# A change to a kernel

A Trainium2 kernel in raw Bass. Each change is traced through the code before it is run; then its result is given, and at the end why.

## The inputs

The reference program's inputs, by name, type and shape:

~~~text
x: float32 [2, 1024, 256]
ctx_1024: float32 [2, 77, 256]
g_xattn: float32 [1]
g_ffn: float32 [1]
L0_xattn_Wq: float32 [256, 256]
L0_xattn_bq: float32 [256]
L0_xattn_Wk: float32 [256, 256]
L0_xattn_bk: float32 [256]
L0_xattn_Wv: float32 [256, 256]
L0_xattn_bv: float32 [256]
L0_ffn_gamma: float32 [256]
L0_ffn_beta: float32 [256]
L0_ffn_router_w: float32 [8, 256]
L0_ffn_W1: float32 [8, 256, 1024]
L0_ffn_W2: float32 [8, 1024, 256]
~~~

## The kernel

This version passes the check below. Parts that the changes do not touch are left out, as marked.

~~~python
from contextlib import ExitStack
import concourse.bass as bass
from concourse import mybir
ALU = mybir.AluOpType
ACT = mybir.ActivationFunctionType
AX = mybir.AxisListType
F32, F16, BF16, I32 = mybir.dt.float32, mybir.dt.float16, mybir.dt.bfloat16, mybir.dt.int32
P = 128
B, S, D = 2, 1024, 256
C = 77
KD = D // P
NT = B * S // P
G = 4
NG = NT // G
E, H = 8, 1024
HC = H // P
CX = C + E
TOP = 2
PAIRS = TOP * NT
GAP = 3
BY_PE = 2
ACT_LANES = 4
OWN = GAP * E
OVER = max(min((TOP * B * S - m * (GAP * P + 1 - P)) // P, m * (B * S // P - GAP)) for m in range(1, E + 1))
TILES = OWN + OVER
EPS = 1e-5
TEMP = 1.5
BETA = 1.0 / D ** 0.5
FILL = [[], [1], [], [], []]
FILL_UPPER = [[1], [2], [], [3], []]
ROUTING_UPPER = []
LATE_LOWER = [[2], [3], [4], [5], [6], [7], [8], [9], [], [10], [11], [], [12], [13], [], [14], [15]]
LATE_UPPER = [[n for n in ns if n not in ROUTING_UPPER + sum(FILL_UPPER, [])] for ns in LATE_LOWER]
W_SCALE, X_SCALE, H_SCALE = 64.0, 16.0, 16.0
CHUNK = KD * H
NW = 2 * E
AHEAD = 3
PEELED = len(LATE_LOWER)
WARM = [12, 2, 8, 12, 4]
UNUSED = TOP * B * S
SURE = 37
BODY = 6
ORDER = list(range(OWN - 6)) + [OWN]
for n in range(6):
    ORDER += [OWN - 6 + n, OWN + 1 + 2 * n, OWN + 2 + 2 * n]
assert len(ORDER) == SURE and sorted(ORDER) == list(range(SURE))
ORDER += range(SURE, TILES)
FIRST_OVER = ORDER.index(OWN)
def own_expert(j):
    return ORDER[j] // GAP if ORDER[j] < OWN else None
def over_no(j):
    return ORDER[j] - OWN
def just_added(j):
    i = j - 1
    while i > 0 and own_expert(i) is not None and own_expert(i) == own_expert(i - 1):
        i -= 1
    return range(i, j)
def gated_attention_moe(nc, x, ctx, g_x, g_f, wq, bq, wk, bk, wv, bv, gamma, beta, router, w1, w2, out):
    with ExitStack() as stack:
        def sb(name, shape, dt=F32):
            return stack.enter_context(nc.sbuf_tensor(name, shape, dt))
        def sem(name):
            return stack.enter_context(nc.semaphore(name))
        u_rows = nc.dram_tensor("u_rows", [B * S, D], F32, kind="Internal").ap()
        z_rows = nc.dram_tensor("z_rows", [B * S + GAP * P, D], F32, kind="Internal").ap()
        w_rows = nc.dram_tensor("w_rows", [UNUSED + GAP * P, 1], F32, kind="Internal").ap()
        ps = stack.enter_context(nc.psum_tensor("ps", [P, 8, 512], F32))
        w = sb("w", [P, AHEAD * CHUNK + NW * 2 * CHUNK], F16)
        w_hi, w_lo = w[:, 0:NW * 2 * CHUNK], w[:, AHEAD * CHUNK:]
        def raw(n):
            return w_lo[:, n * 2 * CHUNK:(n + 1) * 2 * CHUNK].bitcast(F32)
        def half(which, n):
            return which[:, n * 2 * CHUNK:n * 2 * CHUNK + CHUNK]
        never_loaded = w[:, CHUNK:2 * CHUNK].bitcast(F32)
        setup = sb("setup", [P, 3072])
        xs = sb("xs", [P, NT, D])
        arena = sb("arena", [P, 7168])
        def view(start, cols, dt=F32):
            return arena[:, start:start + cols].bitcast(dt) if dt != F32 else arena[:, start:start + cols]
# ... lines 80 to 101 left out
        dstf = view(5780, TILES)
# ... lines 103 to 106 left out
        unused_row = view(6850, -(-TILES // GAP) * GAP)
        zeros = view(7112, GAP)
        pair, src, dst = view(6960, TILES, I32), view(7010, TILES, I32), view(7060, TILES, I32)
        ug = setup[:, 0:4 * D].rearrange("p (s d) -> p s d", s=4)
        gb_row = setup[:, 1024:1024 + 2 * D]
# ... lines 112 to 115 left out
        xh, xl = x_halves[:, :, 0:KD], x_halves[:, :, KD:2 * KD]
        hh = view(1792, 3 * H // 2, F16).rearrange("p (s h) -> p s h", s=3)
        hl = view(3328, 3 * H // 2, F16).rearrange("p (s h) -> p s h", s=3)
        ys = view(4864, 3 * D).rearrange("p (s d) -> p s d", s=3)
        w1_here = xs[:].rearrange("p t d -> p (t d)").bitcast(F16).rearrange("p (b c n) -> p b c n", b=2, c=2)
        ident = sb("ident", [P, P])
        before = sb("before", [P, P], BF16)
        ones_b = sb("ones_b", [P, P], BF16)
        ones_f = sb("ones_f", [P, P])
        lane_no = never_loaded[:, 896:896 + P]
        choice_lane = sb("choice_lane", [P, TOP])
        expert_no = sb("expert_no", [P, G, E])
        ttile_no = sb("ttile_no", [P, NT])
        first_no = sb("first_no", [P, E])
        expo = sb("expo", [P, G])
        vectors = sb("vectors", [P, D + 2 + B * CX])
        bv_sb, g_sb = vectors[:, 0:D], vectors[:, D:D + 2]
        s_bias = vectors[:, D + 2:].rearrange("p (b c) -> p b c", b=B)
        tg = sb("tg", [P, 2])
        cols = sb("cols", [P, KD, 12])
        v_sb = sb("v_sb", [P, B * D])
        gk = sb("gk", [P, KD, B, CX])
        rg = sb("rg", [P, KD, E])
        rgc = gk[:, :, 0, C:CX]
        r_bias = sb("r_bias", [P, E])
# ... lines 141 to 145 left out
        def score_bank(g):
            return ps[:, 2 + 4 * (g % 2), 0:G * CX].rearrange("p (i c) -> p i c", i=G)
# ... lines 148 to 160 left out
        lg = sb("lg", [P, 2, G, E])
        top = sb("top", [P, NT, E])
        top_no = sb("top_no", [P, NT, E], mybir.dt.uint32)
        sel = sb("sel", [P, TOP, NT, E])
        none = sb("none", [P, E], BF16)
        sel_sum = sb("sel_sum", [P, NT * E], BF16)
        edge = sb("edge", [P, E + 1])
        ecnt = sb("ecnt", [P, 4, E])
        ecnt_i = sb("ecnt_i", [P, 2, E], I32)
        slot_w = sb("slot_w", [P, 3])
        etab = sb("etab", [1, TILES + 1], I32)
        smx = never_loaded[:, 864:864 + 2 * NT].rearrange("p (n t) -> p n t", n=2)
        wts = never_loaded[:, 832:832 + TOP * NT].rearrange("p (k t) -> p k t", k=TOP)
        x_in = [sem(f"x_in{g}") for g in range(NG)]
        rows_in, wq_in, wk_in, wv_in, vectors_in = (sem(n) for n in ("rows_in", "wq_in", "wk_in", "wv_in", "vectors_in"))
        x_biased = sem("x_biased")
        w_in = [sem(f"w_in{n}") for n in range(NW)]
        const_made, const_chain, edge_made, pad_written = (
            sem(n) for n in ("const_made", "const_chain", "edge_made", "pad_written"))
        w_hi_made, w_lo_made = sem("w_hi_made"), sem("w_lo_made")
        setup_pe, setup_copied, vectors_made = sem("setup_pe"), sem("setup_copied"), sem("vectors_made")
        ident_made, gates_made, gb16_made = sem("ident_made"), sem("gates_made"), sem("gb16_made")
        stats1, pow1, xn_made = sem("stats1"), sem("pow1"), sem("xn_made")
        x_turned, xT_made = sem("x_turned"), sem("xT_made")
        scored, centred, exped = sem("scored"), sem("centred"), sem("exped")
# ... lines 186 to 195 left out
        lanes_off, act_lanes = sem("lanes_off"), sem("act_lanes")
        at_tile_made, lanes_made, etab_made, codes_made = (
            sem(n) for n in ("at_tile_made", "lanes_made", "etab_made", "codes_made"))
        dve_step = sem("dve_step")
        gathered = [sem(f"gathered{s}") for s in range(4)]
        scattered = [sem(f"scattered{s}") for s in range(3)]
        uT_ready, xf_made, xh_made, x_ready = sem("uT_ready"), sem("xf_made"), sem("xh_made"), sem("x_ready")
        xg_made, xr_made, upper_rows, rows_split, gb_spread, gb_made = (
            sem(n) for n in ("xg_made", "xr_made", "upper_rows", "rows_split", "gb_spread", "gb_made"))
        rows_turned = [sem(f"rows_turned{s}") for s in range(3)]
        h_ready, silu_done = sem("h_ready"), sem("silu_done")
        hh_made, split_done = sem("hh_made"), sem("split_done")
        y_ready, y_out = sem("y_ready"), sem("y_out")
        z_written, weights_made, w_written, dst_made, out_written = (
            sem(n) for n in ("z_written", "weights_made", "w_written", "dst_made", "out_written"))
        weighed = [sem(f"weighed{s}") for s in range(3)]
        w1_in = [sem(f"w1_in{b}") for b in range(2)]
        N_ROWS, N_VECTORS = 6, 3
        N_CONST = 10
        x_view = x.rearrange("b (p i) d -> b p i d", p=P)
        u_view = u_rows.rearrange("(p t) d -> p t d", p=P)
        def group(ap, g):
            return ap[g // 2, :, G * (g % 2):G * (g % 2) + G, :]
        def weight_source(n):
            e = n // 2
            if n % 2 == 0:
                return w1[e].rearrange("(k p) n -> p k n", p=P)
            return w2[e].rearrange("(c p) n -> p c n", p=P)
        def run_tiles(eng, engine, step, drain, more=None):
            for j in range(SURE):
                step(j, j % BODY, j // 3)
            drain(SURE)
            eng.wait_ge(etab_made, 1)
            with eng.If(tiles_used(engine) > SURE):
                if more:
                    more()
                for j in range(SURE, TILES):
                    step(j, j % BODY, j // 3)
                drain(TILES)
        def tiles_used(engine):
            return nc.values_load(etab[0:1, TILES:TILES + 1], engines=(engine,), min_val=0, max_val=TILES,
                                  skip_runtime_bounds_check_because="a count of tiles, which the shapes bound")
        def turned_before(j):
            return sum(1 for i in range(BY_PE, j + 1) if i % 3 == j % 3)
        def late(which, j):
            return which[j] if isinstance(j, int) and j < PEELED else []
        block = stack.enter_context(nc.Block())
        @block.sync
        def _(sp):
            def load_x(g):
                sp.dma_start(xs[:, G * g:G * g + G, :], group(x_view, g)).then_inc(x_in[g], 16)
            load_x(0)
            for w_sb, w, landed in ((wk_sb, wk, wk_in), (wq_sb, wq, wq_in), (wv_sb, wv, wv_in)):
                sp.dma_start(w_sb, w.rearrange("(k p) n -> p k n", p=P)).then_inc(landed, 16)
            load_x(1)
            for g in range(2, NG):
                load_x(g)
            def load_weights(n):
                shape = "p (k n) -> p k n"
                sp.dma_start(raw(n).rearrange(shape, k=KD if n % 2 == 0 else HC), weight_source(n)).then_inc(w_in[n], 16)
            for n in range(NW):
                load_weights(n)
            def turn(j):
                sp.wait_ge(rows_split, j - BY_PE + 1)
                if j >= 3:
                    sp.wait_ge(h_ready, 2 * (j - 2))
                sp.dma_start_transpose(out=x_halves[:, j % 3], in_=halves[:, j % 2]).then_inc(rows_turned[j % 3], 16)
            for j in range(BY_PE, SURE + 2):
                turn(j)
            sp.wait_ge(etab_made, 1)
            with sp.If(tiles_used(mybir.EngineType.SP) > SURE):
                for j in range(SURE + 2, TILES):
                    turn(j)
            def added(n):
                sp.wait_ge(scattered[(n - 1) % 3], 16 * ((n - 1) // 3 + 1))
            sp.wait_ge(etab_made, 1)
            with sp.If(tiles_used(mybir.EngineType.SP) > SURE):
                added(TILES)
            with sp.Else():
                added(SURE)
            sp.dma_start(out.rearrange("b (p i) d -> p b (i d)", p=P),
                         z_rows[0:B * S].rearrange("(p b i) d -> p b (i d)", p=P, b=B)).then_inc(out_written, 16)
            sp.wait_ge(out_written, 16)
        @block.gpsimd
        def _(pool):
            pool.memset(ident[:], 0.0).then_inc(const_chain, 1)
            pool.wait_ge(const_chain, 1)
            pool.affine_select(out=ident[:], in_=ident[:], compare_op=ALU.not_equal, fill=1.0, base=0,
                               pattern=[[-1, P]], channel_multiplier=1).then_inc(ident_made, 1)
            pool.memset(vectors[:], 0.0).then_inc(vectors_made, 1)
            pool.memset(ones_b[:], 1.0).then_inc(warm_made, 1)
            pool.wait_ge(vectors_made, 1)
            pool.dma_start(bv_sb[0:1], bv.unsqueeze(0)).then_inc(vectors_in, 16)
            pool.dma_start(g_sb[0:1, 0:1], g_x.unsqueeze(0)).then_inc(vectors_in, 16)
            pool.dma_start(g_sb[0:1, 1:2], g_f.unsqueeze(0)).then_inc(vectors_in, 16)
            pool.memset(expo[:], -0.5).then_inc(const_made, 1)
            pool.memset(ones_f[:], 1.0).then_inc(const_made, 1)
            pool.wait_ge(const_made, 1)
            def power_x(g):
                pool.wait_ge(stats1, g + 1)
                pool.tensor_tensor(rstd1[:, g % 2], var1[:, g % 2], expo[:], ALU.pow).then_inc(pow1, 1)
                if g >= 2:
                    pool.wait_ge(pow1, g + 1)
                    pool.tensor_tensor(x_bias[:, g % 2], x_bias[:, g % 2], rstd1[:, g % 2], ALU.mult).then_inc(x_biased, 1)
            def power_x2(g):
# ... lines 301 to 310 left out
                pool.wait_ge(res_gated, g + 1)
                pool.tensor_tensor(res_scale[:, 1, g], res_scale[:, 0, g], ones_f[:, 0:G], ALU.add).then_inc(res_coded, 1)
                pool.tensor_tensor(res_scale[:, 2, g], res_scale[:, 0, g], less_mean[:, g], ALU.mult).then_inc(res_coded, 1)
            power_x(0)
            power_x(1)
            pool.memset(edge[:, 0:1], float(P * GAP * (E - 1))).then_inc(edge_made, 1)
            pool.memset(none[:], 0.0).then_inc(none_made, 1)
            pool.memset(zeros, 0.0).then_inc(edge_made, 1)
            pool.wait_ge(edge_made, 2)
            pool.dma_start(w_rows[UNUSED:UNUSED + GAP * P].rearrange("(p i) o -> p (i o)", p=P),
                           zeros).then_inc(pad_written, 16)
            pool.memset(before[:], 1.0).then_inc(const_chain, 1)
            pool.wait_ge(const_chain, 2)
            pool.affine_select(out=before[:], in_=before[:], compare_op=ALU.is_gt, fill=0.0, base=0,
                               pattern=[[1, P]], channel_multiplier=-1).then_inc(const_made, 1)
            def numbers(ap, pattern, base, channel):
                pool.iota(ap, pattern=pattern, base=base, channel_multiplier=channel,
                          allow_small_or_imprecise_dtypes=True).then_inc(const_made, 1)
            numbers(lane_no, [[1, P]], 0, 0)
            numbers(tile_no, [[1, TILES]], 0, 0)
            numbers(first_no[:], [[GAP, E]], -GAP * (E - 1), 0)
            numbers(choice_lane[:], [[NT * P, TOP]], NT, NT)
            numbers(ttile_no[:], [[1, NT]], 0, 0)
            numbers(expert_no[:], [[0, G], [1, E]], 0, 0)
            numbers(unused_row, [[0, -(-TILES // GAP)], [P, GAP]], UNUSED + NT, 1)
            for t in range(NG):
                if t == 0:
                    power_x(2)
                    power_x(3)
                power_x2(t)
            for k in range(TOP):
                pool.wait_ge(at_tile_made, k + 1)
                pool.tensor_tensor(coded[:, k, :, 1], at_tile[:, k],
                                   ttile_no[:].unsqueeze(2).to_broadcast([P, NT, TILES]), ALU.mult).then_inc(codes_made, 1)
            def gather(j):
                col = ORDER[min(j, TILES - 1)]
                pool.indirect_dma_start(out=ug[:, j % 4], out_offset=None, in_=u_rows,
                                        in_offset=bass.IndirectOffsetOnAxis(ap=src[:, col:col + 1], axis=0)
                                        ).then_inc(gathered[j % 4], 16)
            for g in range(NG):
                pool.wait_ge(u_written[g], 16)
            pool.wait_ge(index_made, 1)
            for j in range(4):
                gather(j)
            def weigh(j):
                pool.indirect_dma_start(out=slot_w[:, j % 3:j % 3 + 1], out_offset=None, in_=w_rows,
                                        in_offset=bass.IndirectOffsetOnAxis(ap=pair[:, ORDER[j]:ORDER[j] + 1], axis=0)
                                        ).then_inc(weighed[j % 3], 16)
            pool.wait_ge(uT_ready, 1)
            gather(4)
            pool.wait_ge(pad_written, 16)
            pool.wait_ge(w_written, 16)
            for j in range(3):
                weigh(j)
            pool.wait_ge(z_written, 48)
            pool.wait_ge(dst_made, 1)
            def add_rows(j):
                pool.wait_ge(y_out, j + 1)
                for i in just_added(j) if j > 0 and (own_expert(j) is None or own_expert(j) != own_expert(j - 1)) else ():
                    pool.wait_ge(scattered[i % 3], 16 * (i // 3 + 1))
                pool.indirect_dma_start(out=z_rows, out_offset=bass.IndirectOffsetOnAxis(ap=dst[:, ORDER[j]:ORDER[j] + 1], axis=0),
                                        in_=ys[:, j % 3], in_offset=None, bounds_check=B * S - 1, oob_is_err=False, compute_op=ALU.add).then_inc(scattered[j % 3], 16)
            def rows_of(j):
                if j - 4 < BY_PE:
                    pool.wait_ge(uT_ready, j - 3)
                else:
                    pool.wait_ge(rows_split, j - 3 - BY_PE)
                gather(j)
            for j in (5, 6):
                rows_of(j)
            for j in range(SURE):
                if j + 7 <= SURE + 1:
                    rows_of(j + 7)
                add_rows(j)
                if j + 3 < SURE:
                    weigh(j + 3)
            pool.wait_ge(etab_made, 1)
            with pool.If(tiles_used(mybir.EngineType.Pool) > SURE):
                for j in range(SURE + 2, SURE + 6):
                    rows_of(j)
                for j in range(SURE, SURE + 3):
                    weigh(j)
                for j in range(SURE, TILES):
# ... lines 394 to 396 left out
                    if j + 3 < TILES:
                        weigh(j + 3)
                pool.wait_ge(scattered[(TILES - 1) % 3], 16 * ((TILES - 1) // 3 + 1))
            with pool.Else():
                pool.wait_ge(scattered[(SURE - 1) % 3], 16 * ((SURE - 1) // 3 + 1))
                for j in range(SURE, SURE + 2):
                    pool.wait_ge(gathered[j % 4], 16 * (j // 4 + 1))
        @block.scalar
        def _(act):
            def upper(n):
                act.wait_ge(w_in[n], 16)
                if n >= 2:
                    act.wait_ge(w_lo_made, n - 1)
                act.activation(half(w_hi, n), raw(n), ACT.Copy, scale=W_SCALE).then_inc(w_hi_made, 1)
            def copy(to, of):
                act.activation(to, of, ACT.Copy).then_inc(setup_copied, 1)
            def turned_x(g):
                act.wait_ge(x_turned, g + 1)
                for k in range(KD):
                    act.activation(xT[:, k], ps[:, k], ACT.Copy).then_inc(xT_made, 1)
            def load_rows(to, of):
                act.dma_start(to, of).then_inc(rows_in, 16)
# ... lines 419 to 428 left out
            for k in range(KD):
                act.activation(rg[:, k], cols[:, k, 4:12], ACT.Copy, scale=cols[:, k, 2:3]).then_inc(setup_copied, 1)
            act.wait_ge(setup_pe, 2)
            copy(wqT, ps[:, 4].rearrange("p (m d) -> p m d", m=KD))
# ... lines 433 to 442 left out
            copy(r_bias[:], ps[:, 7, 200:208])
            act.activation(gb16[:], cols[:, :, 2:4], ACT.Copy, scale=X_SCALE).then_inc(gb16_made, 1)
            def norm_x(g):
                act.wait_ge(x_biased, g - 1)
                act.wait_ge(x_turned, g - 1)
                for i in range(G):
                    ins = act.activation(xn[g % 2][:, i], xs[:, G * g + i], ACT.Identity, bias=x_bias[:, g % 2, i:i + 1],
                                         scale=rstd1[:, g % 2, i:i + 1])
                ins.then_inc(xn_made, 1)
            def norm_u(g):
                act.wait_ge(pow2, g + 1)
                if g >= 2:
                    act.wait_ge(u_written[g - 2], 16)
                for i in range(G):
                    ins = act.activation(ub[:, g % 2, i], xs[:, G * g + i], ACT.Identity, bias=u_bias[:, g, i:i + 1],
                                         scale=rstd2[:, 0, g, i:i + 1])
                ins.then_inc(u_made, 1)
            def store_u(g):
                act.wait_ge(u_made, g + 1)
                act.dma_start(u_view[:, G * g:G * g + G, :], ub[:, g % 2]).then_inc(u_written[g], 16)
            def exponentials(g):
                act.wait_ge(centred, g + 1)
                for i in range(G):
                    ins = act.activation(pr[:, g % 2, i], score_bank(g)[:, i, 0:C], ACT.Exp, scale=BETA,
                                         bias=small[:, 0, i:i + 1], accum_out=den[:, g % 2, i:i + 1])
                ins.then_inc(exped, 1)
# ... lines 469 to 474 left out
            for t in range(NG):
                act.wait_ge(p_turned, t + 1)
                act.activation(pT[0:C], ps[0:C, 3], ACT.Copy).then_inc(pT_made, 1)
                if t == 0:
                    act.wait_ge(setup_pe, 6)
# ... lines 480 to 496 left out
                for n in FILL_UPPER[t][:1] if t == 3 else ():
                    upper(n)
                if t >= 1:
                    norm_u(t - 1)
                    store_u(t - 1)
                for n in FILL_UPPER[t] if t < 3 else ():
                    upper(n)
            def residual(g):
                act.wait_ge(res_coded, 2 * g + 2)
                for t in range(G * g, G * g + G):
                    act.activation(xs[:, t], xs[:, t], ACT.Identity, bias=res_scale[:, 2, g, t % G:t % G + 1],
                                   scale=res_scale[:, 1, g, t % G:t % G + 1]).then_inc(res_made, 1)
            def write_z(part):
                act.wait_ge(res_made, part.stop)
                act.dma_start(z_rows[0:B * S].rearrange("(p t) d -> p t d", p=P)[:, part], xs[:, part]).then_inc(z_written, 16)
            act.wait_ge(gb_spread, 1)
            act.activation(gb_row, ps[:, 3], ACT.Copy, scale=X_SCALE).then_inc(gb_made, 1)
            half_nt = slice(0, NT // 2), slice(NT // 2, NT)
            residual(0)
            residual(1)
            norm_u(NG - 1)
            store_u(NG - 1)
            write_z(half_nt[0])
            residual(2)
            residual(3)
            write_z(half_nt[1])
            act.dma_start(z_rows[B * S:B * S + GAP * P].rearrange("(p t) d -> p t d", p=P), xs[:, 0:GAP]).then_inc(z_written, 16)
            for k in range(TOP):
                act.wait_ge(at_tile_made, k + 1)
                act.activation(coded[:, k, :, 0], at_tile[:, k], ACT.Copy, scale=choice_lane[:, k:k + 1]).then_inc(lanes_made, 1)
            act.wait_ge(u_written[NG - 1], 16)
            for n in range(PAIRS - ACT_LANES, PAIRS):
                act.activation(lane_off[:, n - PAIRS + ACT_LANES], lane_no, ACT.Abs, scale=-1.0,
                               bias=slot[:, 2, n:n + 1]).then_inc(lanes_off, 1)
            act.wait_ge(lanes_off, ACT_LANES)
            act.activation(at_lane[:, PAIRS - ACT_LANES:PAIRS], lane_off, ACT.Relu, scale=-1.0,
                           bias=ones_f[:, 0:1]).then_inc(act_lanes, 1)
            for n in ROUTING_UPPER:
                upper(n)
            act.wait_ge(w_centred, 1)
            act.activation(top[:], top[:], ACT.Exp, scale=1.0 / TEMP).then_inc(w_exped, 1)
            def place(j):
                return nc.values_load(etab[0:1, bass.ds(j, 1)] if not isinstance(j, int) else etab[0:1, j:j + 1],
                                      engines=(mybir.EngineType.Activation,), min_val=0, max_val=(E - 1) * 4 * CHUNK,
                                      skip_runtime_bounds_check_because="the table's entries are clamped to the experts")
            def fetch(n):
                if n == 0:
                    act.wait_ge(w_lo_made, NW - 1)
                at = place(OWN + n)
                act.dma_start(w1_here[:, n % 2, 0], w_hi[:, bass.ds(at, CHUNK)]).then_inc(w1_in[n % 2], 16)
                act.dma_start(w1_here[:, n % 2, 1], w_lo[:, bass.ds(at, CHUNK)]).then_inc(w1_in[n % 2], 16)
            def step(j, phase, turn):
                s = phase % 3
# ... lines 550 to 555 left out
                for half in range(2):
                    act.wait_ge(silu_done, j * 2 + (half + 1))
                    if not isinstance(j, int) or j > 2:
                        act.wait_ge(y_ready, j - 2)
                    act.activation(hh[:, s, 512 * half:512 * half + 512], ps[:, 2 + half], ACT.Copy,
                                   scale=H_SCALE).then_inc(hh_made, 1)
                if j == FIRST_OVER - 2:
                    fetch(0)
                    fetch(1)
                if own_expert(j) is None and over_no(j) + 2 < (SURE if j < SURE else TILES) - OWN:
                    fetch(over_no(j) + 2)
                for n in late(LATE_UPPER, j + 1):
                    upper(n)
            act.activation(small[:, 0, 0:1], edge[:, 0:1], ACT.Silu)
            act.wait_ge(weights_made, 1)
            act.dma_start(w_rows[0:UNUSED].rearrange("(k p t) o -> p k (t o)", k=TOP, p=P), wts[:]).then_inc(w_written, 16)
            act.wait_ge(etab_made, 1)
            act.wait_ge(z_written, 48)
            def drain(n):
                pass
            def more():
                for n in (SURE - OWN, SURE - OWN + 1):
                    fetch(n)
            run_tiles(act, mybir.EngineType.Activation, step, drain, more)
        @block.vector
        def _(dve):
            steps = [0]
            def link(ins):
                steps[0] += 1
                ins.then_inc(dve_step, 1)
                dve.wait_ge(dve_step, steps[0])
            def lower(n):
                dve.wait_ge(w_hi_made, n + 1)
                dve.scalar_tensor_tensor(out=half(w_lo, n), in0=raw(n), scalar=W_SCALE, in1=half(w_hi, n),
                                         op0=ALU.mult, op1=ALU.subtract).then_inc(w_lo_made, 1)
            def moments(g, which):
                for i in range(G):
                    ins = dve.bn_stats(stats[:, i], xs[:, G * g + i])
                link(ins)
                for i in range(G):
                    ins = dve.bn_aggr(mv[:, which, g % 2, i], stats[:, i])
                link(ins)
            def variance_x(g):
                dve.wait_ge(x_in[g], 16)
                moments(g, 0)
                dve.tensor_scalar(x_bias[:, g % 2], mv[:, 0, g % 2, :, 0], -1.0, None, ALU.mult)
                dve.tensor_scalar(var1[:, g % 2], mv[:, 0, g % 2, :, 1], EPS, None, ALU.add).then_inc(stats1, 1)
            def norm_x(g):
                if g == 1:
                    dve.wait_ge(setup_pe, 3)
                dve.wait_ge(pow1, g + 1)
                for i in range(G):
                    ins = dve.tensor_scalar(xn[g % 2][:, i], xs[:, G * g + i], mv[:, 0, g % 2, i, 0:1],
                                            rstd1[:, g % 2, i:i + 1], ALU.subtract, ALU.mult)
                ins.then_inc(xn_made, 1)
            def spread_x(g):
                dve.wait_ge(pow1, g + 1)
                link(dve.tensor_tensor(sd1[:, g % 2], var1[:, g % 2], rstd1[:, g % 2], ALU.mult))
            def centre(g):
                dve.wait_ge(scored, g + 1)
                scores = score_bank(g)
                if g >= 2:
                    spread_x(g)
                link(dve.tensor_reduce(small[:, 1], scores[:, :, 0:C], AX.X, ALU.max))
                link(dve.tensor_tensor(lg_x[:, g % 3], scores[:, :, C:CX], sd1[:, g % 2].unsqueeze(2).to_broadcast([P, G, E]),
                                       ALU.mult))
                dve.tensor_scalar(small[:, 0], small[:, 1], -BETA, None, ALU.mult).then_inc(centred, 1)
            def attend(g):
                dve.wait_ge(exped, g + 1)
# ... lines 625 to 638 left out
                dve.tensor_scalar(less_mean[:, g], mean, -1.0, None, ALU.mult)
                dve.tensor_scalar(var2[:, 1, g], var, EPS, None, ALU.add).then_inc(stats2, 1)
                dve.wait_ge(logits_done, g + 1)
                dve.tensor_tensor(lg[:, g % 2], ps[:, 7, 400:400 + G * E].rearrange("p (i e) -> p i e", i=G),
                                  gate[:, g % 2].unsqueeze(2).to_broadcast([P, G, E]), ALU.mult).then_inc(u_logits_read, 1)
            def logits(g):
                dve.wait_ge(u_logits_read, g + 1)
                link(dve.tensor_tensor(lg[:, g % 2], lg[:, g % 2], lg_x[:, g % 3], ALU.add))
                dve.wait_ge(pow2, g + 1)
                link(dve.tensor_tensor(lg[:, g % 2], lg[:, g % 2], rstd2[:, 0, g].unsqueeze(2).to_broadcast([P, G, E]), ALU.mult))
                link(dve.tensor_tensor(lg[:, g % 2], lg[:, g % 2], r_bias[:].unsqueeze(1).to_broadcast([P, G, E]), ALU.add))
            def choose(g):
# ... lines 651 to 661 left out
                dve.tensor_tensor(sel_sum[:, G * E * g:G * E * (g + 1)].rearrange("p (i e) -> p i e", i=G),
                                  sel[:, 0, own], sel[:, 1, own], ALU.add).then_inc(ranked, 1)
            variance_x(0)
            norm_x(0)
# ... lines 666 to 709 left out
            link(dve.tensor_reduce(slot[:, 0], picked.rearrange("p k t e -> p (k t) e"), AX.X, ALU.add))
            link(dve.tensor_tensor(slot_i[:, 0], slot[:, 0], ahead_of_own.rearrange("p k t -> p (k t)"), ALU.add))
            dve.tensor_scalar(slot_i[:, 1], slot_i[:, 0], 7, None, ALU.arith_shift_right)
            link(dve.tensor_scalar(slot_i[:, 2], slot_i[:, 0], P - 1, None, ALU.bitwise_and))
            link(dve.tensor_copy(slot[:, 1:3], slot_i[:, 1:3]))
            tile_of = slot[:, 1].rearrange("p (k t) -> p k t", k=TOP)
            for k in range(TOP):
                ins = dve.tensor_tensor(at_tile[:, k], tile_no.unsqueeze(1).to_broadcast([P, NT, TILES]),
                                        tile_of[:, k].unsqueeze(2).to_broadcast([P, NT, TILES]), ALU.is_equal)
                ins.then_inc(at_tile_made, 1)
            for n in range(0, PAIRS - ACT_LANES, 8):
                m = min(8, PAIRS - ACT_LANES - n)
                if n == 24:
                    dve.wait_ge(u_written[NG - 1], 16)
                dve.tensor_tensor(at_lane[:, n:n + m], lane_no.unsqueeze(1).to_broadcast([P, m, P]),
                                  slot[:, 2, n:n + m].unsqueeze(2).to_broadcast([P, m, P]), ALU.is_equal).then_inc(coded_made, 1)
            dve.wait_ge(coded_out, 1)
            code = ps[:, 7, 256:256 + TILES]
            link(dve.scalar_tensor_tensor(out=dstf, in0=code, scalar=0.0, in1=unused_row[:, 0:TILES],
                                          op0=ALU.is_equal, op1=ALU.mult))
            link(dve.scalar_tensor_tensor(out=pair, in0=code, scalar=float(-NT), in1=dstf, op0=ALU.add, op1=ALU.add))
            dve.tensor_scalar(src, pair, B * S - 1, None, ALU.bitwise_and).then_inc(index_made, 1)
            link(dve.tensor_scalar(slot_i2, pair, 12, 11, ALU.arith_shift_right, ALU.arith_shift_left))
            dve.wait_ge(index_made, 1)
            dve.tensor_tensor(dst, src, slot_i2, ALU.add).then_inc(dst_made, 1)
            link(dve.scalar_tensor_tensor(out=ecnt[0:1, 3], in0=edge[0:1, 1:E + 1], scalar=1.0 / P, in1=first_no[0:1],
                                          op0=ALU.mult, op1=ALU.add))
            link(dve.scalar_tensor_tensor(out=ecmp, in0=tile_no[0:1, 0:OVER].unsqueeze(2).to_broadcast([1, OVER, E]),
                                          scalar=float(-GAP), in1=ecnt[0:1, 3].unsqueeze(1).to_broadcast([1, OVER, E]),
                                          op0=ALU.add, op1=ALU.is_ge))
            link(dve.tensor_reduce(etab_f, ecmp, AX.X, ALU.add))
            dve.tensor_scalar(etab[:, TILES:TILES + 1], ecnt[0:1, 3, E - 1:E], float(OWN + GAP), None, ALU.add)
            dve.tensor_scalar(etab[:, OWN:TILES], etab_f, float(E - 1), float(4 * CHUNK), ALU.min, ALU.mult).then_inc(etab_made, 1)
            link(dve.tensor_copy(smx[:, 0], top[:, :, 0]))
            dve.tensor_tensor(top[:], top[:], smx[:, 0].unsqueeze(2).to_broadcast([P, NT, E]), ALU.subtract).then_inc(w_centred, 1)
            dve.wait_ge(w_exped, 1)
            link(dve.tensor_reduce(smx[:, 1], top[:], AX.X, ALU.add))
            link(dve.reciprocal(smx[:, 0], smx[:, 1]))
            link(dve.tensor_scalar(smx[:, 1], smx[:, 0], tg[:, 1:2], 1.0 / (W_SCALE * H_SCALE), ALU.mult, ALU.mult))
            for k in range(TOP):
                ins = dve.tensor_tensor(wts[:, k], top[:, :, k], smx[:, 1], ALU.mult)
            ins.then_inc(weights_made, 1)
            def prepare(j, s):
                dve.wait_ge(uT_ready, j + 1)
                for k in range(KD):
                    ins = dve.tensor_scalar(xf[:, k], ps[:, 6, k * P:(k + 1) * P], gb16[:, k, 0:1], gb16[:, k, 1:2],
                                            ALU.mult, ALU.add)
                ins.then_inc(xf_made, 1)
                dve.wait_ge(xf_made, j + 1)
                dve.tensor_copy(xh[:, s], xf).then_inc(xh_made, 1)
                dve.wait_ge(xh_made, j + 1)
                dve.tensor_tensor(xl[:, s], xf, xh[:, s], ALU.subtract).then_inc(x_ready, 1)
            def split_rows(j):
                dve.wait_ge(gathered[j % 4], 16 * (j // 4 + 1))
                dve.tensor_tensor(xg, ug[:, j % 4], gb_row[:, 0:D], ALU.mult).then_inc(xg_made, 1)
                dve.wait_ge(xg_made, j - BY_PE + 1)
                dve.tensor_tensor(xr, xg, gb_row[:, D:2 * D], ALU.add).then_inc(xr_made, 1)
                dve.wait_ge(xr_made, j - BY_PE + 1)
                if j - 2 >= BY_PE:
                    dve.wait_ge(rows_turned[(j - 2) % 3], 16 * turned_before(j - 2))
                dve.tensor_copy(halves[:, j % 2, 0:D], xr).then_inc(upper_rows, 1)
                dve.wait_ge(upper_rows, j - BY_PE + 1)
                dve.tensor_tensor(halves[:, j % 2, D:2 * D], xr, halves[:, j % 2, 0:D], ALU.subtract).then_inc(rows_split, 1)
            def evacuate(j, s, turn):
                dve.wait_ge(y_ready, j + 1)
                if not isinstance(turn, int) or turn > 0:
                    dve.wait_ge(scattered[s], turn * 16)
                dve.wait_ge(weighed[s], turn * 16 + 16)
                dve.tensor_scalar(ys[:, s], ps[:, 7, 0:D], slot_w[:, s:s + 1], None, ALU.mult).then_inc(y_out, 1)
            def lower_hidden(j, s):
                for half in range(2):
                    part = slice(512 * half, 512 * half + 512)
                    dve.wait_ge(hh_made, j * 2 + (half + 1))
                    dve.scalar_tensor_tensor(out=hl[:, s, part], in0=ps[:, 2 + half], scalar=H_SCALE, in1=hh[:, s, part],
                                             op0=ALU.mult, op1=ALU.subtract).then_inc(split_done, 1)
# ... lines 785 to 799 left out
            def drain(n):
                evacuate(n - 2, (n - 2) % 3, (n - 2) // 3)
                evacuate(n - 1, (n - 1) % 3, (n - 1) // 3)
            run_tiles(dve, mybir.EngineType.DVE, step, drain)
        @block.tensor
        def _(pe):
            def keep_warm(times, bank):
                for _ in range(times):
                    pe.matmul(ps[:, bank].rearrange("p (n q) -> p n q", n=4), ones_b[:],
                              ones_b[:].unsqueeze(1).to_broadcast([P, 4, P]), start=True, stop=True)
# ... lines 810 to 837 left out
            def turn_x(g):
                pe.wait_ge(xn_made, g + 1)
                for i in range(G):
                    for k in range(KD):
                        ins = pe.transpose(ps[:, k, i * P:(i + 1) * P], xn[g % 2][:, i, k * P:(k + 1) * P], ident[:])
                ins.then_inc(x_turned, 1)
            def score(g):
                if g >= 2:
                    pe.wait_ge(exped, g - 1)
                b = g // 2
                pe.matmul(score_bank(g), ones_f[:], s_bias[:, b].unsqueeze(1).to_broadcast([P, G, CX]), start=True, stop=False)
                pe.wait_ge(xT_made, KD * (g + 1))
                for i in range(G):
                    for k in range(KD):
                        ins = pe.matmul(score_bank(g)[:, i], xT[:, k, i * P:(i + 1) * P],
                                        gk[:, k, b], start=False, stop=(i == G - 1 and k == KD - 1))
                ins.then_inc(scored, 1)
            def turn_p(g):
                pe.wait_ge(exped, g + 1)
                for i in range(G):
                    ins = pe.transpose(ps[0:C, 3, i * P:(i + 1) * P], pr[:, g % 2, i], ident[:])
                ins.then_inc(p_turned, 1)
            def attend(g):
                pe.wait_ge(pT_made, g + 1)
                if g >= 1:
                    pe.wait_ge(x2_made, g)
                for i in range(G):
                    ins = pe.matmul(ps[:, 4 + i // 2, D * (i % 2):D * (i % 2) + D], pT[0:C, i * P:(i + 1) * P],
                                    v_sb[0:C, (g // 2) * D:(g // 2 + 1) * D], start=True, stop=True)
                ins.then_inc(attended, 1)
            def turn_v(b, bank):
                for k in range(KD):
                    ins = pe.transpose(ps[:, bank, k * C:(k + 1) * C], v_sb[0:C, b * D + k * P:b * D + (k + 1) * P], ident[0:C, 0:C])
                ins.then_inc(setup_pe, 1)
            def route_v(b, bank):
                for k in range(KD):
                    ins = pe.matmul(ps[0:C, bank, 320:320 + E], vT[:, k, b], rgc[:, k], start=(k == 0), stop=(k == KD - 1))
                ins.then_inc(setup_pe, 1)
            def route(g):
                if g >= 1:
                    pe.wait_ge(u_logits_read, g)
                for i in range(G):
                    ins = pe.matmul(ps[:, 7, 400 + i * E:400 + (i + 1) * E], pT[0:C, i * P:(i + 1) * P], vr[0:C, g // 2],
                                    start=True, stop=True)
                ins.then_inc(logits_done, 1)
# ... lines 883 to 900 left out
            def values(b, bank):
                for k in range(KD):
                    pe.matmul(ps[0:C, bank, 0:D], ctxT[:, k, b * C:(b + 1) * C], wv_sb[:, k], start=(k == 0), stop=False)
                return pe.matmul(ps[0:C, bank, 0:D], ones_f[:, 0:C], bv_sb, start=False, stop=True)
# ... lines 905 to 941 left out
            def count(t):
                later = NT - t
                ins = pe.matmul(ps[:, 1, (t + 1) * E:(NT + 1) * E].rearrange("p (t e) -> p t e", e=E), ones_b[:],
                                sel_sum[:, t * E:(t + 1) * E].unsqueeze(1).to_broadcast([P, later, E]),
                                start=False, stop=(t == NT - 1))
                return ins
            def rank(t, n):
                pe.matmul(ps[:, 1, t * E:(t + n) * E], before[:], sel_sum[:, t * E:(t + n) * E], start=False, stop=False)
# ... lines 950 to 962 left out
            for n in range(PAIRS):
# ... lines 964 to 967 left out
                if n % NT == 0:
                    pe.wait_ge(codes_made, n // NT + 1)
                    pe.wait_ge(lanes_made, n // NT + 1)
                for c in range(2):
# ... lines 972 to 974 left out
            def turn_rows(j):
                pe.wait_ge(gathered[j % 4], 16 * (j // 4 + 1))
                if j > 0:
                    pe.wait_ge(x_ready, j)
                for k in range(KD):
                    ins = pe.transpose(ps[:, 6, k * P:(k + 1) * P], ug[:, j % 4, k * P:(k + 1) * P], ident[:])
                ins.then_inc(uT_ready, 1)
            def hidden(j, s, between=None):
                if j < BY_PE:
                    pe.wait_ge(x_ready, j + 1)
                else:
                    pe.wait_ge(rows_turned[s], 16 * turned_before(j))
                e = own_expert(j)
                if e is not None:
# ... lines 989 to 1006 left out
            def back(j, s, at):
                pe.wait_ge(split_done, j * 2 + 2)
                pe.wait_ge(w_lo_made, 2 * own_expert(j) + 2 if own_expert(j) is not None else NW)
                if not isinstance(j, int) or j > 0:
                    pe.wait_ge(y_out, j)
                o = ps[:, 7, 0:D]
                for c in range(HC):
                    first = at + (2 * CHUNK + c * D)
                    part = slice(first, first + D) if own_expert(j) is not None else bass.ds(first, D)
                    hi, lo = hh[:, s, c * P:(c + 1) * P], hl[:, s, c * P:(c + 1) * P]
                    pe.matmul(o, hi, w_hi[:, part], start=(c == 0), stop=False)
                    pe.matmul(o, hi, w_lo[:, part], start=False, stop=False)
                    ins = pe.matmul(o, lo, w_hi[:, part], start=False, stop=(c == HC - 1))
                ins.then_inc(y_ready, 1)
            def place(j):
                if own_expert(j) is not None:
                    return 4 * CHUNK * own_expert(j)
                return nc.values_load(etab[0:1, ORDER[j]:ORDER[j] + 1],
                                      engines=(mybir.EngineType.PE,), min_val=0, max_val=(E - 1) * 4 * CHUNK,
                                      skip_runtime_bounds_check_because="the table's entries are clamped to the experts")
            known = {}
            def step(j, phase, turn):
                s = phase % 3
                if j == FIRST_OVER:
                    pe.wait_ge(etab_made, 1)
                at = place(j)
                if j + 1 < BY_PE:
                    hidden(j, s, lambda: turn_rows(j + 1))
                else:
                    hidden(j, s)
                if j not in (0, SURE):
                    back(j - 1, (s + 2) % 3, known["last"])
                known["last"] = at
            keep_warm(WARM[3], 0)
            turn_rows(0)
            keep_warm(WARM[4], 0)
            def drain(n):
                back(n - 1, (n - 1) % 3, place(n - 1))
            run_tiles(pe, mybir.EngineType.PE, step, drain)
_INS = ["x", "ctx_1024", "g_xattn", "g_ffn", "L0_xattn_Wq", "L0_xattn_bq", "L0_xattn_Wk", "L0_xattn_bk",
        "L0_xattn_Wv", "L0_xattn_bv", "L0_ffn_gamma", "L0_ffn_beta", "L0_ffn_router_w", "L0_ffn_W1", "L0_ffn_W2"]
def kernel(**inputs):
    import numpy as _np
    import concourse.bacc as _bacc
    from concourse import mybir as _mybir
    from concourse.bass_utils import run_bass_kernel_spmd as _run
    nc = _bacc.Bacc("TRN2", target_bir_lowering=False, num_devices=1)
    arrays, args = {}, []
    for name in _INS:
        a = _np.ascontiguousarray(inputs[name])
        arrays[f"in_{name}"] = a
        args.append(nc.dram_tensor(f"in_{name}", a.shape, _mybir.dt.from_np(a.dtype), kind="ExternalInput").ap())
    out = nc.dram_tensor("out_0", (B, S, D), F32, kind="ExternalOutput").ap()
# ... lines 1060 to 1063 left out
~~~

## The check

Each version is built for the chip and then run in the instruction-level simulator with its race detector on. The run must end, and the outputs must be finite and agree with the reference within bounds. A version can fail by a data race, a semaphore race, a deadlock, NaN or inf, wrong values, a read of memory that it has not written, or a refusal by the build. The simulator fills memory that was never written with NaN and refuses most reads of bytes that still belong to an earlier tile. The race detector takes semaphore waits and drains, with what follows from them, as order. Queue order serves between TensorE's matmuls and transposes, except in the row-tile case below; on another engine it does not order a compute instruction's write after an earlier compute instruction's read, whatever the distance. It also counts as data races, when nothing orders them, two engines on one PSUM bank and 32-partition quadrant, reads included; two matmuls from different row tiles of one tiling mode into one bank and quadrant; and two Pool instructions in which different Q7 cores both read or both write the same 16 partitions, the cores being counted from each operand's start partition. A wait on an engine's compute instruction covers its earlier compute instructions. Most reads of SBUF or PSUM bytes last written under another tensor's name are refused, padding included.

## Change 1, to the kernel above

~~~diff
--- before.py
+++ after.py
@@ -62,7 +62,6 @@
         def sem(name):
             return stack.enter_context(nc.semaphore(name))
         u_rows = nc.dram_tensor("u_rows", [B * S, D], F32, kind="Internal").ap()
-        z_rows = nc.dram_tensor("z_rows", [B * S + GAP * P, D], F32, kind="Internal").ap()
         w_rows = nc.dram_tensor("w_rows", [UNUSED + GAP * P, 1], F32, kind="Internal").ap()
         ps = stack.enter_context(nc.psum_tensor("ps", [P, 8, 512], F32))
         w = sb("w", [P, AHEAD * CHUNK + NW * 2 * CHUNK], F16)
@@ -125,7 +124,7 @@
         lane_no = never_loaded[:, 896:896 + P]
         choice_lane = sb("choice_lane", [P, TOP])
         expert_no = sb("expert_no", [P, G, E])
-        ttile_no = sb("ttile_no", [P, NT])
+        ttile_no = never_loaded[:, 864:864 + TOP * NT].rearrange("p (k t) -> p k t", k=TOP)
         first_no = sb("first_no", [P, E])
         expo = sb("expo", [P, G])
         vectors = sb("vectors", [P, D + 2 + B * CX])
@@ -170,6 +169,7 @@
         slot_w = sb("slot_w", [P, 3])
         etab = sb("etab", [1, TILES + 1], I32)
         smx = never_loaded[:, 864:864 + 2 * NT].rearrange("p (n t) -> p n t", n=2)
+        wts_turned = never_loaded[0:TOP * NT, 0:P]
         wts = never_loaded[:, 832:832 + TOP * NT].rearrange("p (k t) -> p k t", k=TOP)
         x_in = [sem(f"x_in{g}") for g in range(NG)]
         rows_in, wq_in, wk_in, wv_in, vectors_in = (sem(n) for n in ("rows_in", "wq_in", "wk_in", "wv_in", "vectors_in"))
@@ -206,14 +206,14 @@
         h_ready, silu_done = sem("h_ready"), sem("silu_done")
         hh_made, split_done = sem("hh_made"), sem("split_done")
         y_ready, y_out = sem("y_ready"), sem("y_out")
-        z_written, weights_made, w_written, dst_made, out_written = (
-            sem(n) for n in ("z_written", "weights_made", "w_written", "dst_made", "out_written"))
+        z_written, weights_made, w_written, dst_made, weights_turned, weights_copied = (
+            sem(n) for n in ("z_written", "weights_made", "w_written", "dst_made", "weights_turned", "weights_copied"))
         weighed = [sem(f"weighed{s}") for s in range(3)]
         w1_in = [sem(f"w1_in{b}") for b in range(2)]
         N_ROWS, N_VECTORS = 6, 3
         N_CONST = 10
-        x_view = x.rearrange("b (p i) d -> b p i d", p=P)
-        u_view = u_rows.rearrange("(p t) d -> p t d", p=P)
+        x_view, out_view = (ap.rearrange("b (i p) d -> b p i d", p=P) for ap in (x, out))
+        u_view = u_rows.rearrange("(t p) d -> p t d", p=P)
         def group(ap, g):
             return ap[g // 2, :, G * (g % 2):G * (g % 2) + G, :]
         def weight_source(n):
@@ -268,14 +268,16 @@
                     turn(j)
             def added(n):
                 sp.wait_ge(scattered[(n - 1) % 3], 16 * ((n - 1) // 3 + 1))
+            sp.wait_ge(z_written, 32)
             sp.wait_ge(etab_made, 1)
             with sp.If(tiles_used(mybir.EngineType.SP) > SURE):
-                added(TILES)
+                for n in range(TILES - 2, TILES + 1):
+                    added(n)
             with sp.Else():
-                added(SURE)
-            sp.dma_start(out.rearrange("b (p i) d -> p b (i d)", p=P),
-                         z_rows[0:B * S].rearrange("(p b i) d -> p b (i d)", p=P, b=B)).then_inc(out_written, 16)
-            sp.wait_ge(out_written, 16)
+                for n in range(SURE - 2, SURE + 1):
+                    added(n)
+                for j in range(SURE, SURE + 2):
+                    sp.wait_ge(rows_turned[j % 3], 16 * turned_before(j))
         @block.gpsimd
         def _(pool):
             pool.memset(ident[:], 0.0).then_inc(const_chain, 1)
@@ -329,10 +331,10 @@
             numbers(lane_no, [[1, P]], 0, 0)
             numbers(tile_no, [[1, TILES]], 0, 0)
             numbers(first_no[:], [[GAP, E]], -GAP * (E - 1), 0)
-            numbers(choice_lane[:], [[NT * P, TOP]], NT, NT)
-            numbers(ttile_no[:], [[1, NT]], 0, 0)
+            numbers(choice_lane[:], [[0, TOP]], 1, 1)
+            numbers(ttile_no, [[B * S, TOP], [P, NT]], 0, 0)
             numbers(expert_no[:], [[0, G], [1, E]], 0, 0)
-            numbers(unused_row, [[0, -(-TILES // GAP)], [P, GAP]], UNUSED + NT, 1)
+            numbers(unused_row, [[0, -(-TILES // GAP)], [P, GAP]], UNUSED + 1, 1)
             for t in range(NG):
                 if t == 0:
                     power_x(2)
@@ -341,7 +343,7 @@
             for k in range(TOP):
                 pool.wait_ge(at_tile_made, k + 1)
                 pool.tensor_tensor(coded[:, k, :, 1], at_tile[:, k],
-                                   ttile_no[:].unsqueeze(2).to_broadcast([P, NT, TILES]), ALU.mult).then_inc(codes_made, 1)
+                                   ttile_no[:, k].unsqueeze(2).to_broadcast([P, NT, TILES]), ALU.mult).then_inc(codes_made, 1)
             def gather(j):
                 col = ORDER[min(j, TILES - 1)]
                 pool.indirect_dma_start(out=ug[:, j % 4], out_offset=None, in_=u_rows,
@@ -362,14 +364,15 @@
             pool.wait_ge(w_written, 16)
             for j in range(3):
                 weigh(j)
-            pool.wait_ge(z_written, 48)
+            pool.wait_ge(z_written, 32)
             pool.wait_ge(dst_made, 1)
             def add_rows(j):
                 pool.wait_ge(y_out, j + 1)
                 for i in just_added(j) if j > 0 and (own_expert(j) is None or own_expert(j) != own_expert(j - 1)) else ():
                     pool.wait_ge(scattered[i % 3], 16 * (i // 3 + 1))
-                pool.indirect_dma_start(out=z_rows, out_offset=bass.IndirectOffsetOnAxis(ap=dst[:, ORDER[j]:ORDER[j] + 1], axis=0),
-                                        in_=ys[:, j % 3], in_offset=None, bounds_check=B * S - 1, oob_is_err=False, compute_op=ALU.add).then_inc(scattered[j % 3], 16)
+                pool.indirect_dma_start(out=out.rearrange("b s d -> (b s) d"), out_offset=bass.IndirectOffsetOnAxis(ap=dst[:, ORDER[j]:ORDER[j] + 1], axis=0),
+                                        in_=ys[:, j % 3], in_offset=None, bounds_check=B * S - 1, oob_is_err=False,
+                                        compute_op=ALU.add).then_inc(scattered[j % 3], 16)
             def rows_of(j):
                 if j - 4 < BY_PE:
                     pool.wait_ge(uT_ready, j - 3)
@@ -506,21 +509,20 @@
                 for t in range(G * g, G * g + G):
                     act.activation(xs[:, t], xs[:, t], ACT.Identity, bias=res_scale[:, 2, g, t % G:t % G + 1],
                                    scale=res_scale[:, 1, g, t % G:t % G + 1]).then_inc(res_made, 1)
-            def write_z(part):
+            def write_z(b):
+                part = slice(NT // 2 * b, NT // 2 * (b + 1))
                 act.wait_ge(res_made, part.stop)
-                act.dma_start(z_rows[0:B * S].rearrange("(p t) d -> p t d", p=P)[:, part], xs[:, part]).then_inc(z_written, 16)
+                act.dma_start(out_view[b], xs[:, part]).then_inc(z_written, 16)
             act.wait_ge(gb_spread, 1)
             act.activation(gb_row, ps[:, 3], ACT.Copy, scale=X_SCALE).then_inc(gb_made, 1)
-            half_nt = slice(0, NT // 2), slice(NT // 2, NT)
             residual(0)
             residual(1)
             norm_u(NG - 1)
             store_u(NG - 1)
-            write_z(half_nt[0])
+            write_z(0)
             residual(2)
             residual(3)
-            write_z(half_nt[1])
-            act.dma_start(z_rows[B * S:B * S + GAP * P].rearrange("(p t) d -> p t d", p=P), xs[:, 0:GAP]).then_inc(z_written, 16)
+            write_z(1)
             for k in range(TOP):
                 act.wait_ge(at_tile_made, k + 1)
                 act.activation(coded[:, k, :, 0], at_tile[:, k], ACT.Copy, scale=choice_lane[:, k:k + 1]).then_inc(lanes_made, 1)
@@ -567,10 +569,12 @@
                 for n in late(LATE_UPPER, j + 1):
                     upper(n)
             act.activation(small[:, 0, 0:1], edge[:, 0:1], ACT.Silu)
-            act.wait_ge(weights_made, 1)
-            act.dma_start(w_rows[0:UNUSED].rearrange("(k p t) o -> p k (t o)", k=TOP, p=P), wts[:]).then_inc(w_written, 16)
+            act.wait_ge(weights_turned, 1)
+            act.activation(wts_turned, ps[0:TOP * NT, 7, 256:256 + P], ACT.Copy).then_inc(weights_copied, 1)
+            act.wait_ge(weights_copied, 1)
+            act.dma_start(w_rows[0:UNUSED].rearrange("(n p) o -> n (p o)", p=P), wts_turned).then_inc(w_written, 16)
             act.wait_ge(etab_made, 1)
-            act.wait_ge(z_written, 48)
+            act.wait_ge(z_written, 32)
             def drain(n):
                 pass
             def more():
@@ -727,7 +731,7 @@
             code = ps[:, 7, 256:256 + TILES]
             link(dve.scalar_tensor_tensor(out=dstf, in0=code, scalar=0.0, in1=unused_row[:, 0:TILES],
                                           op0=ALU.is_equal, op1=ALU.mult))
-            link(dve.scalar_tensor_tensor(out=pair, in0=code, scalar=float(-NT), in1=dstf, op0=ALU.add, op1=ALU.add))
+            link(dve.scalar_tensor_tensor(out=pair, in0=code, scalar=-1.0, in1=dstf, op0=ALU.add, op1=ALU.add))
             dve.tensor_scalar(src, pair, B * S - 1, None, ALU.bitwise_and).then_inc(index_made, 1)
             link(dve.tensor_scalar(slot_i2, pair, 12, 11, ALU.arith_shift_right, ALU.arith_shift_left))
             dve.wait_ge(index_made, 1)
@@ -1040,6 +1044,8 @@
             keep_warm(WARM[3], 0)
             turn_rows(0)
             keep_warm(WARM[4], 0)
+            pe.wait_ge(weights_made, 1)
+            pe.transpose(ps[0:TOP * NT, 7, 256:256 + P], wts.rearrange("p k t -> p (k t)"), ident[:]).then_inc(weights_turned, 1)
             def drain(n):
                 back(n - 1, (n - 1) % 3, place(n - 1))
             run_tiles(pe, mybir.EngineType.PE, step, drain)
~~~

### Trace

1. Hunks in order.
   - `z_rows` (DRAM) goes.
   - `ttile_no` moves from its own tensor to `never_loaded[:, 864:896]`, shape [P, 2, 16]. New `wts_turned` is `never_loaded[0:32, 0:128]`.
   - Semaphores: `out_written` goes, `weights_turned` and `weights_copied` come.
   - `x_view`, `out_view` and `u_view` use "(i p)" order in place of "(p i)".
   - SP's tail loses the copy from `z_rows` to `out`. It now waits for `z_written` 32, three `scattered` counts and two `rows_turned` counts.
   - Pool: three `iota` calls and the `ttile_no[:, k]` operand change, the wait becomes `z_written` 32, and the scatter-add targets `out`.
   - ACT: `write_z(b)` writes `out_view[b]`, the padding DMA goes, and a copy from PSUM bank 7 precedes the `w_rows` store.
   - DVE: `pair` subtracts 1 instead of NT.
   - PE: a wait on `weights_made` and a transpose into `ps[0:32, 7, 256:384]`.

2. Token order. `group(x_view, g)` puts token b*1024 + i*128 + p in `xs[p, t]` with t = 8b + i, so the flat row is 128t + p. `u_view` "(t p) d" stores xs tile t, partition p, at that same row. `out_view[b]` takes `xs[:, 8b:8b+8]`, again row 128t + p. All 2048 rows of `out` get a residual. The three views agree, and the batch of a group is still g // 2, which is what `s_bias[:, b]` needs.

3. The codes. `choice_lane` is p + 1; `ttile_no[:, k, t]` is 2048k + 128t. Their sum is 2048k + 128t + p + 1, at least 1, so zero still means empty. `pair` = code - 1 = 2048k + 128t + p, from 0 to 4095. Could a half-precision `coded` round these? Its definition is in left-out lines. The parts are 1..128 and 128 times 0..31, each exact even in eight significant bits. No rounding arises.

4. Unused slots. `unused_row` = 4097 + 128i + p, so `pair` = 4096 + 128i + p, inside `w_rows`' 4480 rows and the 384 zeros stored at UNUSED. `src` = 128i + p, a valid row. `dst` = src + 2048, hence 2048..2431. Does the scatter now run past `out`, which has 2048 rows? `bounds_check=B * S - 1, oob_is_err=False` stands on the call: those rows are dropped. For k = 1, `pair >> 12` is 0, so real rows stay below 2048.

5. Weights in DRAM. `wts` is [P, (k t)] with 32 columns. The transpose gives [32, 128]: partition n = 16k + t, column p. "(n p) o -> n (p o)" stores row 128n + p = 2048k + 128t + p, equal to `pair`. Operands: fp32 input on 128 partitions, `ident` 128x128, PSUM output of 512 bytes in one bank. ACT may read PSUM and write SBUF, and the DMA starts from SBUF. Legal.

6. Memory in `never_loaded`. It is w columns 2048..4095. `half(w_hi, n)` uses even chunks; `raw(n)` starts at chunk 3; `half(w_lo, n)` uses odd chunks from 3. Chunk 1 is untouched by weights. In fp32 columns: `wts_turned` 0..127, `wts` 832..863, `smx` and `ttile_no` both 864..895, `lane_no` 896..1023. The only printed overlap is `smx` on `ttile_no`.

7. Can DVE's `tensor_copy(smx[:, 0], ...)` overwrite `ttile_no` before Pool has read it? Pool's two reads increment `codes_made`. PE waits `codes_made` 1 at n = 0 and 2 at n = 16. DVE passes `coded_out` 1 before forming `code`, then writes `smx` much later. The increment of `coded_out` is in left-out lines, but `code` needs all 32 pairs, so it has to follow the second wait. Pool's `iota` write precedes its own reads, with `const_made` still totalling 10; Pool waits `at_tile_made`, and each core reads the partitions it wrote. The overlap is ordered through PE.

8. Bank 7. Before the transpose, DVE reads `code` there; both reads are linked and precede `weights_made`, which PE awaits. After it, ACT copies under `weights_turned`. Next writer: `back(0)` in PE step 1. It waits `split_done` 2, which DVE gives after `hh_made` 2, which ACT gives in step 0 after it has waited `weights_copied` 1. So ACT's read is over before PE writes. DVE's next bank-7 read, `evacuate`, waits `y_ready`. Between, `prepare` reads bank 6 and `hh` comes from banks 2 and 3. The Trainium skill's PSUM page makes any two engines on one bank and quadrant a collision; this chain keeps them apart. The transpose clears bits of bank 7, but no group is open there and `back` begins with `start=(c == 0)`.

9. Does the new wait on PE close a cycle? `weights_made` needs DVE past `w_exped`, from ACT past `w_centred`. ACT then stops at `weights_turned`, which needs PE past `turn_rows(0)`, that is `gathered[0]`. Pool issues that after `u_written` and `index_made`, both from instructions before the stops. Pool itself waits `w_written` only after `gather(4)`, which needs `uT_ready` 1, already given by `turn_rows(0)`. DVE reaches `weights_made` before `prepare`. No cycle.

10. `z_written`. Two DMAs of 16 each remain; all three waiters ask for 32, the full total, so a partial count cannot satisfy them. ACT's wait also guards `w1_here`, which lies over `xs`: both `write_z` reads have finished before `fetch(0)`.

11. Adding into `out`. Pool waits for both residual DMAs before its first add. The DMA page warns that an accumulate holds nothing between its read and write. Tiles of one expert hold distinct tokens, and `just_added` waits for the preceding run at each change of expert or over tile. Removed padding rows are never reached, by step 4.

12. SP tail. Without extra tiles: n = 35, 36, 37 wait for tiles 34, 35 and 36, counts 192, 192 and 208, on three different semaphores, each the last value. `rows_turned` for 37 and 38: turns 4, 7, ..., 37 are 12, giving 192; turns 2, 5, ..., 38 are 13, giving 208. `turn(38)` needs `h_ready` 72 of 74. With extra tiles, TILES - 2..TILES likewise wait for the last three. All are reachable, and `out` is complete at the end.

13. Forecast. No fault was found in numbering, bounds, order or counts. The riskiest access is the transpose and copy through bank 7, closed by `act.wait_ge(weights_copied, 1)` ahead of the steps, together with `pe.wait_ge(split_done, j * 2 + 2)`. What remains is the chance of another use of `never_loaded` columns 0..127 in left-out lines. The version should pass.

Verdict before the run: it passes the check (chance of passing: 86 in 100).

### Result

The version passed the check. It also gave the right result on a Trainium2 chip.

## Why change 1 passed

A near version failed with a semaphore race:

~~~text
SemaphoreRace: The program ends on core 0 but no engine of the core is ordered after these semaphore increments. Wait for each on core 0 before the program ends (a plain Pool drain also waits for Pool's own DMAs):
  semaphore $200 rows_turned1: SP (I-181) (incremented it to 192)
  semaphore $201 rows_turned2: SP (I-184) (incremented it to 208)
~~~

From that version to this one:

~~~diff
--- before.py
+++ after.py
@@ -277,4 +277,6 @@
                 for n in range(SURE - 2, SURE + 1):
                     added(n)
+                for j in range(SURE, SURE + 2):
+                    sp.wait_ge(rows_turned[j % 3], 16 * turned_before(j))
         @block.gpsimd
         def _(pool):
~~~

The easiest place to break was SP's tail. Change 1 removes the copy to `out` and `sp.wait_ge(out_written, 16)`, while SP still issues transposes 37 and 38 before knowing whether more than 37 tiles exist. If not, the printed PE steps stop at tile 36, so no `hidden` needs those two.

The added loop, `sp.wait_ge(rows_turned[j % 3], 16 * turned_before(j))`, orders their ends. Tile 37 is the 12th turn in slot 1 (4, 7, ..., 37): 192. Tile 38 is the 13th in slot 2 (2, 5, ..., 38): 208. Without it, the message names exactly `rows_turned1` at 192 and `rows_turned2` at 208. The deciding rule is the message's: "Wait for each on core 0 before the program ends".

In the kernel before change 1 the wait on the later SP copy likely covered them in the check. The Trainium skill's DMA page says in general that completion is not FIFO per issuing engine. No chip run of the near version is shown.

The values hold too: `src`, `u_view` and `out_view` share row 128t + p, and `pair` and the transposed weights share row 2048k + 128t + p.

The trace in hindsight. The forecast was right. Step 12 decided the tail: it recounted 192 and 208 for `rows_turned` and found both reachable. It did not say that these waits take over from the removed `out_written` wait, and step 13 ranked bank 7 as the riskiest access instead. Step 3 rested on the left-out definition of `coded`, step 7 on the left-out increment of `coded_out`, and step 12's total of 74 on left-out lines of `hidden`. The pass settles the doubt about `never_loaded` columns 0..127 for this check, and the chip run gave the right result as well.

To carry over. When a final DMA and its wait are removed from a queue, list the earlier DMAs on that queue that no consumer waits for, here transposes issued ahead of the tile count, and check that each full semaphore count is waited for before the end.
